# A change to a kernel

A Trainium2 kernel in Tile. Each change is traced through the code before it is run; then its result is given, and at the end why.

## The inputs

From the reference program:

~~~python
kernel_name = 'mk_gnn_ffn_d4_gnn_r16_22e692'
~~~

The reference program's inputs, by name, type and shape:

~~~text
x: float32 [3125, 256]
src: int32 [50000]
dst: int32 [50000]
edge_attr_256: float32 [50000, 256]
L0_gnn_W: float32 [256, 8, 32]
L0_gnn_att_src: float32 [8, 32]
L0_gnn_att_dst: float32 [8, 32]
L0_gnn_bias: float32 [256]
L0_ffn_gate_w: float32 [256, 16]
L0_ffn_gate_b: float32 [16]
L0_ffn_w1: float32 [16, 256, 512]
L0_ffn_b1: float32 [16, 512]
L0_ffn_w2: float32 [16, 512, 256]
L0_ffn_b2: float32 [16, 256]
L0_ffn_gamma: float32 [256]
L0_ffn_beta: float32 [256]
L1_gnn_W: float32 [8, 256, 32]
L1_gnn_a_src: float32 [8, 32]
L1_gnn_a_dst: float32 [8, 32]
L1_ffn_Wr: float32 [256, 8]
L1_ffn_br: float32 [8]
L1_ffn_W1: float32 [8, 256, 512]
L1_ffn_b1: float32 [8, 512]
L1_ffn_W2: float32 [8, 512, 256]
L1_ffn_b2: float32 [8, 256]
L1_ffn_gamma: float32 [256]
L1_ffn_beta: float32 [256]
L2_gnn_W1: float32 [256, 8, 32]
L2_gnn_a_src1: float32 [8, 32]
L2_gnn_a_dst1: float32 [8, 32]
L2_gnn_b1: float32 [256]
L2_gnn_W2: float32 [256, 1, 256]
L2_gnn_a_src2: float32 [1, 256]
L2_gnn_a_dst2: float32 [1, 256]
L2_gnn_b2: float32 [256]
L2_ffn_W_gat: float32 [256, 16]
L2_ffn_att_src: float32 [4, 4]
L2_ffn_att_dst: float32 [4, 4]
L2_ffn_b_gat: float32 [16]
L2_ffn_ln_gamma: float32 [16]
L2_ffn_ln_beta: float32 [16]
L2_ffn_W1: float32 [4, 256, 512]
L2_ffn_b1: float32 [4, 512]
L2_ffn_W2: float32 [4, 512, 256]
L2_ffn_b2: float32 [4, 256]
L2_ffn_edge_index: int32 [2, 65536]
L3_gnn_Wq: float32 [256, 256]
L3_gnn_bq: float32 [256]
L3_gnn_Wk: float32 [256, 256]
L3_gnn_bk: float32 [256]
L3_gnn_Wv: float32 [256, 256]
L3_gnn_bv: float32 [256]
L3_gnn_We: float32 [256, 256]
L3_gnn_Ws: float32 [256, 256]
L3_gnn_bs: float32 [256]
L3_ffn_Wr: float32 [256, 8]
L3_ffn_br: float32 [8]
L3_ffn_W1: float32 [8, 256, 256]
L3_ffn_b1: float32 [8, 256]
L3_ffn_g1: float32 [8, 256]
L3_ffn_be1: float32 [8, 256]
L3_ffn_m1: float32 [8, 256]
L3_ffn_v1: float32 [8, 256]
L3_ffn_W2: float32 [8, 256, 256]
L3_ffn_b2: float32 [8, 256]
L3_ffn_g2: float32 [8, 256]
L3_ffn_be2: float32 [8, 256]
L3_ffn_m2: float32 [8, 256]
L3_ffn_v2: float32 [8, 256]
L3_ffn_Wo: float32 [8, 256, 256]
L3_ffn_bo: float32 [8, 256]
~~~

## The kernel

This version passes the check below. Parts that the changes do not touch are left out, as marked.

~~~python
import math
from contextlib import ExitStack
import concourse.bass as bass
import concourse.tile as tile
from concourse import mybir
from concourse.masks import make_identity
from concourse._compat import with_exitstack
F32 = mybir.dt.float32
BF16 = mybir.dt.bfloat16
I32 = mybir.dt.int32
U32 = mybir.dt.uint32
AF = mybir.ActivationFunctionType
ALU = mybir.AluOpType
AX = mybir.AxisListType
PSUM = bass.MemoryType.PSUM
DRAM = bass.MemoryType.DRAM
P = 128
C = 256
KC = C // P
N = 3125
NT = 25
NP = NT * P
BIG = 1e30
G = 4
GW = 8
GB = 64
GV = 4
NB = 5
KH = 32
HB = 3
HN = 3
SLOTS = [5, 6, 7, 8, 8, 9, 9, 10, 10, 11, 11, 12, 13, 13, 14, 15, 16, 17, 18, 20, 23, 27, 31, 26, 5]
BINS = 2 * KH + 1
BLOCKS = [(b * 512, min(512, NP - b * 512)) for b in range((NP + 511) // 512)]
def pool_of(tc, **kw):
    return tc.tile_pool(reuse_waits="tile", **kw)
# ... lines 37 to 43 left out
class Kernel:
# ... lines 45 to 47 left out
        self.const = ctx.enter_context(pool_of(tc, name="const", bufs=1))
        self.dram = ctx.enter_context(pool_of(tc, name="dram", bufs=1, space=DRAM))
        c = self.const
        self.ident = c.tile([P, P], F32, name="ident")
# ... lines 52 to 54 left out
        self.row = c.tile([P, P], F32, name="row")
        nc.gpsimd.iota(self.row, pattern=[[1, P]], base=0, channel_multiplier=0, allow_small_or_imprecise_dtypes=True)
        self.part = c.tile([P, 1], F32, name="part")
        nc.gpsimd.iota(self.part, pattern=[[0, 1]], base=0, channel_multiplier=1, allow_small_or_imprecise_dtypes=True)
        self.node = c.tile([P, NT], F32, name="node")
        nc.gpsimd.iota(self.node, pattern=[[P, NT]], base=0, channel_multiplier=1, allow_small_or_imprecise_dtypes=True)
        self.before = c.tile([P, P], F32, name="before")
        nc.vector.tensor_scalar(self.before, self.row, self.part, None, op0=ALU.is_lt)
        self.after = c.tile([P, P], F32, name="after")
        nc.vector.tensor_scalar(self.after, self.row, self.part, None, op0=ALU.is_gt)
# ... lines 65 to 72 left out
        self.xs = c.tile([P, NT, C], F32, name="xs")
# ... lines 74 to 79 left out
        src = bass.AP(tensor=ap.tensor, offset=ap.offset, ap=[[0, P], [1, width]])
# ... lines 81 to 87 left out
        with pool_of(tc, name=name + "_l", bufs=1) as lp, pool_of(tc, name=name + "_p", bufs=1, space=PSUM) as pp:
# ... lines 89 to 96 left out
    def stats(self, pool, src, t0, n, name):
        nc = self.nc
        mv = pool.tile([P, n, 2], F32, name=name + "_mv", bufs=NT // n)
# ... lines 100 to 103 left out
        rs = pool.tile([P, n], F32, name=name + "_rs", bufs=NT // n)
# ... lines 105 to 107 left out
    def norm(self, pool, z):
        for t0 in range(0, NT, NB):
            mv, rs = self.stats(pool, self.xs, t0, NB, "ln")
# ... lines 111 to 113 left out
    def transposed(self, psum, z, zT, then=None):
# ... lines 115 to 125 left out
    def scatter(self, table, idx, in_, group):
        i = self.nc.gpsimd.indirect_dma_start(
            out=table, out_offset=bass.IndirectOffsetOnAxis(ap=idx, axis=0), in_=in_, in_offset=None)
        self.tc.declare_no_dep(i.ins, group=group, reason="every edge or node has a row of its own")
        self.tc.add_to_no_dep_group(group, i.ins)
        return i
    def edges_by_destination(self, name, src_ap, dst_ap, E, zc):
        nc, tc = self.nc, self.tc
        L = Edges()
        T = L.T = (E + P - 1) // P
# ... lines 136 to 143 stand in the diff
        with pool_of(tc, name="s0", bufs=1) as sp:
            L.tab = sp.tile([P, T, 3], I32, name="tab")
            dst = sp.tile([P, T], I32, name="dst")
            src = sp.tile([P, T], I32, name="src")
            if rest:
                nc.vector.memset(dst[96:, :], NP - 1)
                nc.vector.memset(src[96:, :], 0)
# ... lines 151 to 165 left out
            with pool_of(tc, name="sp0", bufs=1, space=PSUM) as pp:
# ... lines 167 to 176 left out
                L.wrong = self.const.tile([1, 1], I32, name="wrong")
                nc.vector.tensor_copy(L.wrong, total)
            r = nc.values_load(L.wrong[0:1, 0:1], min_val=0, max_val=P)
# ... lines 180 to 186 stand in the diff
            L.all = self.dram.tile([P, T, 3], I32, name=name + "_all")
            nc.sync.dma_start(out=L.all, in_=L.tab)
            with pool_of(tc, name="bp", bufs=1, space=PSUM) as pp:
                for _ in self.bounds(L, sp, pp, table, dstf):
# ... lines 191 to 196 left out
    def counting_sort(self, L, src, dst, dstf):
        nc, tc = self.nc, self.tc
        T, Ep, name = L.T, L.Ep, L.name
        table = self.dram.tile([Ep, 3], I32, name=name + "_table")
        with pool_of(tc, name="s1", bufs=1) as sp, pool_of(tc, name="s2", bufs=2) as wp:
# ... lines 202 to 233 left out
                po = pp.tile([32, 1], F32, name="po")
# ... lines 235 to 247 left out
                    hp = pp.tile([32, G, P], F32, name="hp", bufs=1)
# ... lines 249 to 292 left out
        def exchange(src, dst, h, flip, in_psum=False):
# ... lines 294 to 331 left out
    def sort_packed(self, name, src_ap, dst_ap, E, zc):
        nc, tc = self.nc, self.tc
        L = Edges()
        T = L.T = E // P
        L.Ep = E
        L.name, L.zc, L.group, L.heads = name, zc, GB, 4
        self.edge_tiles(L)
        with ExitStack() as scope:
# ... lines 340 to 357 left out
            L.table = self.dram.tile([P, T], F32, name=name + "_dst")
            nc.sync.dma_start(out=L.table, in_=dstf)
            L.sources = self.dram.tile([P, T], I32, name=name + "_src")
            nc.sync.dma_start(out=L.sources, in_=ij[:, 0, :])
        return L
    def sorted_bounds(self, L, sp, pp):
        dstf = sp.tile([P, L.T], F32, name="dstf3")
        self.nc.sync.dma_start(out=dstf, in_=L.table)
        yield from self.bounds(L, sp, pp, L.table, dstf)
# ... lines 367 to 374 stand in the diff
        nc.vector.memset(dnext, -5.0)
        nc.sync.dma_start(out=dnext[: P - 1, :], in_=L.table[1:, 0:1])
        self.marks(L, sp, dstf, dnext)
    def bounds(self, L, sp, pp, table, dstf):
        nc, tc, T, Ep = self.nc, self.tc, L.T, L.Ep
        heads = pp.tile([P, P], F32, name="heads")
        nc.tensor.transpose(heads, dstf[:, 0:1].to_broadcast([P, P]), self.ident)
# ... lines 382 to 388 left out
        at = sp.tile([P, NT], I32, name="at")
# ... lines 390 to 407 left out
        nc.vector.tensor_scalar(nxt, self.row, 1.0, self.part, op0=ALU.add, op1=ALU.is_equal)
# ... lines 409 to 422 left out
        nc.vector.scalar_tensor_tensor(dump, self.node, float(Ep), first, op0=ALU.add, op1=ALU.subtract)
# ... lines 424 to 438 left out
        nc, const, T, zc, name = self.nc, self.const, L.T, L.zc, L.name
        L.first = const.tile([P, NT], I32, name=name + "_first")
        L.end = const.tile([P, NT], I32, name=name + "_end")
        L.dst0 = const.tile([P, 1], I32, name=name + "_dst0")
        L.Z = self.dram.tile([L.Ep + NP, zc], F32, name=name + "_Z")
# ... lines 444 to 447 left out
    def mark_tiles(self, L, pool):
        T, name = L.T, L.name
        L.keep = pool.tile([P, T], F32, name=name + "_keep")
        L.cont = pool.tile([P, 1], F32, name=name + "_cont")
        NG = (T + L.group - 1) // L.group
        L.penG = pool.tile([P, NG * L.heads * (L.group + 1) + 1], F32, name=name + "_penG")
        L.CM = pool.tile([P, P], F32, name=name + "_CM")
        L.fix = pool.tile([P, 1], I32, name=name + "_fix")
        L.penL = pool.tile([8, P + 1], F32, name=name + "_penL")
    def chain_marks(self, L, sp, dstf):
        nc, tc, T = self.nc, self.tc, L.T
        GW, GH = L.group, L.heads
# ... lines 460 to 469 left out
        with pool_of(tc, name="cmp", bufs=1, space=PSUM) as pp:
# ... lines 471 to 487 left out
        nc, tc, T = self.nc, self.tc, L.T
# ... lines 489 to 497 left out
        S = self.S = Rows()
        const = self.const
        NR = HB + NT
        S.src = const.tile([P, S.total], I32, name="r_src")
        S.pen = const.tile([P, S.total], F32, name="r_pen")
        S.at = const.tile([P, len(S.groups)], I32, name="r_at")
        S.id = const.tile([P, NT], I32, name="r_id")
        S.to = const.tile([P, HN, HB * P], F32, name="r_to")
        S.of = const.tile([P, HB, HN, P], F32, name="r_of")
        S.head = const.tile([P, HB], F32, name="r_head")
        S.many = const.tile([P, HN], F32, name="r_many")
        S.penH = const.tile([8, HB * P + 1], F32, name="r_penH")
        S.bad = const.tile([1, 1], I32, name="r_bad")
# ... lines 511 to 520 left out
        nc.vector.tensor_scalar(real, self.node, float(N), None, op0=ALU.is_lt)
        data = new([P, NT, 3], "r_data")
# ... lines 523 to 537 left out
        after, ones = new([P, P], "r_after", BF16), new([P, P], "r_ones", BF16)
# ... lines 539 to 569 left out
        at = keep.rearrange("p b t -> p (b t)").rearrange("p (t b) -> p t b", b=BINS)
# ... lines 571 to 576 left out
        table = self.dram.tile([NP, 3], F32, name="r_table")
# ... lines 578 to 586 left out
        fb = NT - HN
        nh = n[:, fb:]
        nc.vector.tensor_scalar(S.many, nh, 0.0, None, op0=ALU.is_gt)
# ... lines 590 to 592 left out
        ps = pp.tile([P, 2, HN], F32, name="r_small", bufs=1)
# ... lines 594 to 613 left out
        of = pp.tile([P, HB, 3], F32, name="r_small", bufs=1)
# ... lines 615 to 617 left out
        row = new([P, HB, 3], "r_row")
# ... lines 619 to 628 left out
        nc.vector.tensor_scalar(S.head, part, 0.0, None, op0=ALU.is_equal)
# ... lines 630 to 663 left out
        ps = pp.tile([1, 1], F32, name="r_small", bufs=1)
# ... lines 665 to 687 left out
        nc, tc, T = self.nc, self.tc, L.T
        table = self.dram.tile([NP, L.zc], F32, name=tag + "_D")
# ... lines 690 to 692 left out
        with pool_of(tc, name=tag + "z", bufs=1) as sp:
# ... lines 694 to 706 left out
        with pool_of(tc, name=tag + "aw", bufs=2) as sp:
# ... lines 708 to 716 left out
        nc, tc, T, Ep = self.nc, self.tc, L.T, L.Ep
# ... lines 718 to 723 left out
        with pool_of(tc, name=tag + "k", bufs=1) as kp:
# ... lines 725 to 736 left out
                zT = sp.tile([P, KC, NP], F32, name="zT")
# ... lines 738 to 779 left out
    def weigh(self, L, carry, vp, pp, t, n, l, g, H, dh):
        nc = self.nc
        W = H * (dh + 1)
        vals = lambda x: x.rearrange("p n (h d) -> p n h d", h=H)
        flat = lambda x: x.rearrange("p h n -> p (h n)")
        heads = lambda x: x.rearrange("p (h d) -> p h d", h=H)
        prev = None
        if carry is None:
            nc.vector.memset(l[:, :, 0:1], -BIG)
        else:
            nc.vector.tensor_copy(l[:, :, 0:1], carry[1])
        if n < GW:
            nc.vector.memset(l[:, :, n + 1 :], -BIG)
        o = t // GW * 8 * (GW + 1)
        n1 = H * (GW + 1)
        f = vp.tile([P, n1], F32, name="f")
        m = vp.tile([P, H, GW + 1], F32, name="m")
        nc.vector.tensor_tensor_scan(f, L.penG[:, o : o + n1], flat(l), -BIG, op0=ALU.add, op1=ALU.max)
        nc.vector.tensor_tensor_scan(
            flat(m)[:, ::-1], L.penG[:, o + 1 : o + 1 + n1][:, ::-1], f[:, ::-1], -BIG, op0=ALU.add, op1=ALU.max)
        d = vp.tile([P, H, GW + 1], F32, name="d")
        nc.vector.tensor_tensor(d, l, m, ALU.subtract)
        e = pp.tile([P, H, GW + 1], F32, name="e", bufs=1)
        nc.scalar.activation(e, d, AF.Exp)
        nc.scalar.copy(g[:, :n, W:].rearrange("p n h -> p h n"), m[:, :, 1 : n + 1])
        if carry is not None:
            prev = vp.tile([P, W], F32, name="acc")
            nc.vector.tensor_tensor(heads(prev), heads(carry[0]), e[:, :, 0:1].to_broadcast([P, H, dh + 1]), ALU.mult)
        for j0 in range(0, n, GV):
            k = min(GV, n - j0)
            v = pp.tile([P, GV, W], F32, name="v", bufs=1)
            nc.vector.tensor_tensor(
                vals(v)[:, :k], vals(g[:, j0 : j0 + k, :W]),
                e[:, :, j0 + 1 : j0 + k + 1].rearrange("p h n -> p n h").unsqueeze(3).to_broadcast([P, k, H, dh + 1]), ALU.mult)
            for j in range(k):
                to = g[:, j0 + j, :W]
                if prev is None:
                    nc.vector.tensor_copy(to, v[:, j, :])
                else:
                    nc.vector.scalar_tensor_tensor(
                        to, prev, L.keep[:, t + j0 + j : t + j0 + j + 1], v[:, j, :], op0=ALU.mult, op1=ALU.add)
                prev = to
        return prev, m[:, :, n : n + 1]
# ... lines 823 to 828 left out
        with pool_of(tc, name=tag + "n", bufs=3) as np_, pool_of(tc, name=tag + "np", bufs=1, space=PSUM) as pp:
# ... lines 830 to 861 left out
    def join_chunks(self, L, tag, OUT, R, mR, H, dh):
# ... lines 863 to 866 left out
        with pool_of(tc, name=tag + "j", bufs=1) as sp, pool_of(tc, name=tag + "jp", bufs=1, space=PSUM) as pp:
            F = sp.tile([P, W + H], F32, name="fixrow")
# ... lines 869 to 902 left out
        def load(w):
            self.nc.sync.dma_start(out=w[:, :, :Fh], in_=ap.rearrange("(k p) f -> p k f", p=P))
        return load
    def add_to_x(self, t, v):
        self.nc.vector.tensor_tensor(self.xs[:, t, :], self.xs[:, t, :], v, ALU.add)
# ... lines 908 to 916 left out
        with pool_of(tc, name="g0", bufs=1) as sp:
# ... lines 918 to 927 left out
        with pool_of(tc, name="g1", bufs=1) as sp:
            def load(w):
                for k in range(KC):
                    nc.sync.dma_start(
                        out=w[:, k, :C].rearrange("p (h d) -> p h d", h=8),
                        in_=a["L1_gnn_W"][:, k * P : (k + 1) * P, :].rearrange("h p d -> p h d"))
# ... lines 934 to 939 left out
        with pool_of(tc, name="g2", bufs=1) as sp:
# ... lines 941 to 954 left out
    def gnn3_edges(self, L):
        nc, tc, a, T, Ep = self.nc, self.tc, self.a, L.T, L.Ep
        H, dh = 8, 32
# ... lines 958 to 963 left out
        with pool_of(tc, name="g3t", bufs=1) as sp, pool_of(tc, name="g3tp", bufs=2, space=PSUM) as pp:
# ... lines 965 to 978 left out
            zT = sp.tile([P, KC, NP], F32, name="zT")
# ... lines 980 to 997 left out
            self.transposed(pp, z, zT, project)
        with pool_of(tc, name="g3k", bufs=1) as kp:
            R = kp.tile([P, W], F32, name="R")
            mR = kp.tile([P, H], F32, name="mR")
            we = kp.tile([P, KC, C], F32, name="we")
# ... lines 1003 to 1008 stand in the diff
                pairs = [(t, j) for t in range(0, T, GW) for j in range(0, min(GW, T - t), 2)]
                at, proj = {}, {}
                def project(i):
# ... lines 1012 to 1014 left out
                    n = min(GW, T - t)
                    if j == 0:
                        at[t] = vp.tile([P, GW, C], F32, name="at", bufs=2)
# ... lines 1018 to 1065 left out
        self.E = self.dram.tile([E, C], F32, name="E")
# ... lines 1067 to 1122 left out
    def gnn3_rows(self):
# ... lines 1124 to 1129 left out
        with pool_of(tc, name="r3t", bufs=1) as sp, pool_of(tc, name="r3tp", bufs=2, space=PSUM) as pp:
# ... lines 1131 to 1140 left out
            zT = sp.tile([P, KC, NP], F32, name="zT")
            def project(t):
                o = sp.tile([P, 4, C], F32, name="qskv", bufs=3)
                for i in (0, 2):
                    ps = pp.tile([P, 2, C], F32, name=f"ps{i}")
                    for k in range(KC):
                        nc.tensor.matmul(ps, zT[:, k, t * P : (t + 1) * P], w[:, k, i : i + 2, :], start=(k == 0), stop=(k == KC - 1))
                    nc.vector.tensor_tensor(o[:, i : i + 2, :], ps, b[:, i : i + 2, :], ALU.add)
                nc.vector.tensor_tensor(o[:, 1, :], o[:, 1, :], self.xs[:, t, :], ALU.add)
# ... lines 1150 to 1158 stand in the diff
        bo = f3.tile([8, C], F32, name="bo")
        nc.sync.dma_start(out=bo, in_=a["L3_ffn_bo"])
        self.bn3 = []
        EC = 16
        for i in "12":
            cols = self.columns(f3, [a[f"L3_ffn_{x}{i}"] for x in ("b", "g", "be", "m", "v")], EC, "bn" + i)
            b_, ga, be, m_, v_ = (cols[:, j * EC : (j + 1) * EC] for j in range(5))
            nc.scalar.activation(v_, v_, AF.Sqrt, bias=self.eps3)
            nc.vector.reciprocal(v_, v_)
            nc.vector.tensor_tensor(v_, v_, ga, ALU.mult)
            nc.vector.tensor_tensor(b_, b_, m_, ALU.subtract)
            nc.vector.tensor_tensor(b_, b_, v_, ALU.mult)
# ... lines 1171 to 1184 stand in the diff
                self.gather(qh[:, t, :], row_of(QX), S.id[:, fb + t : fb + t + 1])
# ... lines 1186 to 1231 stand in the diff
                    for b_ in range(HB):
                        nc.tensor.transpose(ps[:, b_ * P : (b_ + 1) * P], mh[:, b_, :], self.ident)
                    self.mT = vp.tile([H, HB * P], F32, name="mT", bufs=1)
                    nc.scalar.copy(self.mT, ps)
# ... lines 1236 to 1246 left out
                def scale():
                    v = sums[:, :, :C].rearrange("p b (h d) -> p b h d", h=H)
                    nc.vector.tensor_tensor(v, v, ms.unsqueeze(3).to_broadcast([P, HB, H, dh]), ALU.mult)
                    w_ = sums[:, :, C : C + H]
                    nc.vector.tensor_tensor(w_, w_, ms, ALU.mult)
                def total(t):
                    ps = misc([P, C + 2 * H])
# ... lines 1254 to 1259 stand in the diff
                n, t0 = len(u), u[0]
                mv = mvs.pop(t0)
                hold = {}
                def root():
                    rs = hold["rs"] = vp.tile([P, 4], F32, name="rs")
                    hold["z"] = vp.tile([P, 4, C], F32, name="z4", bufs=1)
                    nc.scalar.activation(rs[:, :n], mv[:, :n, 1], AF.Sqrt, bias=self.eps5)
                def norm(j):
                    rs, z = hold["rs"], hold["z"]
# ... lines 1269 to 1303 stand in the diff
                    k = min(2, n - j0)
# ... lines 1305 to 1319 stand in the diff
                light = i >= HB
# ... lines 1321 to 1328 stand in the diff
                    else:
                        x = qx if t < fb else qh[:, t - fb, :]
                        nc.scalar.copy(q_, x[:, :C])
# ... lines 1332 to 1340 stand in the diff
                nc.vector.tensor_tensor(k_, k_, q_.unsqueeze(1).to_broadcast([P, n, C]), ALU.mult)
                l = vp.tile([P, H, GW + 1], F32, name="l")
# ... lines 1343 to 1345 left out
                nc.vector.tensor_tensor(ln, ln, S.pen[:, o : o + n].unsqueeze(1).to_broadcast([P, H, n]), ALU.add)
# ... lines 1347 to 1369 left out
                if was is not None:
# ... lines 1371 to 1373 left out
                    nc.vector.tensor_tensor(heads(scaled), heads(was), e0.unsqueeze(2).to_broadcast([P, H, dh]), ALU.mult)
                    old = vp.tile([P, H], F32, name="old")
# ... lines 1376 to 1382 stand in the diff
                for j, x in enumerate(terms):
                    nc.tensor.matmul(acc, self.ident, x, start=(j == 0), stop=(j == len(terms) - 1))
                if last and not light:
                    nc.scalar.copy(sums[:, i, :C], acc)
                    nc.scalar.copy(sums[:, i, C : C + H], den)
                    nc.scalar.copy(mh[:, i, :], m)
                    if i == HB - 1:
                        todo += many_join()
                elif last:
                    def finish(t=t, den=den, acc=acc):
                        u = unit_of[t]
                        r = vp.tile([P, H], F32, name="r")
                        nc.vector.tensor_scalar(r, den, 1e-16, None, op0=ALU.add)
                        nc.vector.reciprocal(r, r)
                        nc.vector.tensor_tensor(heads(ys), heads(acc), r.unsqueeze(2).to_broadcast([P, H, dh]), ALU.mult)
                        nc.vector.tensor_tensor(self.xs[:, t, :], self.xs[:, t, :], ys, ALU.add)
                        if u[0] not in mvs:
# ... lines 1400 to 1412 stand in the diff
        w = s.shape[2]
        mx = pool.tile([P, n, 8], F32, name=tag + "_mx")
# ... lines 1415 to 1450 left out
    def experts(self, E, F, load1, load2, func, b1, g, zT, acc, tag, beside):
        nc, tc = self.nc, self.tc
        FC = F // P
        with pool_of(tc, name=tag + "b", bufs=1) as bp, pool_of(tc, name=tag + "bp", bufs=1, space=PSUM) as bpp, \
                pool_of(tc, name=tag + "w", bufs=2) as wp, pool_of(tc, name=tag + "h", bufs=2) as hp, \
                pool_of(tc, name=tag + "wp", bufs=3, space=PSUM) as pp:
            work = beside(bp, bpp)
            for e in range(E):
                w1 = wp.tile([P, KC, F], F32, name="w1")
                w2 = wp.tile([P, FC, C], F32, name="w2")
                load1(e, w1)
                load2(e, w2)
                for b0, n in BLOCKS:
                    hT = hp.tile([P, FC, 512], F32, name="hT")
                    for f in range(FC):
                        ps = pp.tile([P, 512], F32, name="ps1")
                        for k in range(KC):
                            nc.tensor.matmul(ps[:, :n], w1[:, k, f * P : (f + 1) * P], zT[:, k, b0 : b0 + n], start=(k == 0), stop=(k == KC - 1))
                        nc.scalar.activation(hT[:, f, :n], ps[:, :n], func, bias=b1[:, e * FC + f : e * FC + f + 1])
                    for i in range(n // P):
                        t = b0 // P + i
                        po = pp.tile([P, C], F32, name="ps2")
                        for f in range(FC):
                            nc.tensor.matmul(po, hT[:, f, i * P : (i + 1) * P], w2[:, f, :], start=(f == 0), stop=(f == FC - 1))
                        nc.vector.scalar_tensor_tensor(acc[:, t, :], po, g(e, t), acc[:, t, :], op0=ALU.mult, op1=ALU.add)
                    for _ in range(6):
                        next(work, None)
            for _ in work:
                pass
# ... lines 1480 to 1504 left out
    def ffn0(self, beside):
        nc, tc, a = self.nc, self.tc, self.a
        E, F = 16, 512
# ... lines 1508 to 1516 left out
    def routed_experts(self, sp, z, ix, pr, beside):
        nc, tc, a = self.nc, self.tc, self.a
        E, F, TS = 16, 512, 256
        FC = F // P
# ... lines 1521 to 1595 left out
        NI = TS // P
# ... lines 1597 to 1650 left out
    def ffn1(self, beside):
        nc, tc, a = self.nc, self.tc, self.a
        E, F = 8, 512
        FC = F // P
# ... lines 1655 to 1681 left out
            def index(e, per, k, i0):
                t = sp.tile([P, 1], I32, name=f"idx{i0}_{e}_{k}")
                f = sp.tile([P, 1], F32, name=f"idf{i0}_{e}_{k}")
                nc.vector.tensor_scalar(f, ixf[:, 0, e : e + 1], float(per), float(k * P), op0=ALU.mult, op1=ALU.add)
                nc.vector.tensor_tensor(t, f, self.part, ALU.add)
                return t
# ... lines 1688 to 1713 left out
    def ffn2(self, L):
        nc, tc, a, T, Ep = self.nc, self.tc, self.a, L.T, L.Ep
        E, F, H, dh = 4, 512, 4, 4
        FC = F // P
# ... lines 1718 to 1724 left out
        with pool_of(tc, name="f2", bufs=1) as sp:
# ... lines 1726 to 1730 left out
            every = lambda i: rows[:, i, :].unsqueeze(1).to_broadcast([P, NT, S])
# ... lines 1732 to 1746 left out
            zT = sp.tile([P, KC, NP], F32, name="zT")
            with pool_of(tc, name="f2z", bufs=1) as zp, pool_of(tc, name="f2tp", bufs=3, space=PSUM) as pp:
# ... lines 1749 to 1751 left out
                def project(t):
                    ps = pp.tile([P, S + 2 * H], F32, name="hps")
                    for k in range(KC):
                        nc.tensor.matmul(ps, zT[:, k, t * P : (t + 1) * P], w[:, k, :], start=(k == 0), stop=(k == KC - 1))
                    nc.scalar.copy(vals(hs[:, t : t + 1, :W])[:, 0, :, :dh], ps[:, :S].rearrange("p (h d) -> p h d", h=H))
                    nc.vector.tensor_copy(hs[:, t, W:], ps[:, S : S + H])
                    nc.vector.tensor_copy(D[:, t, :H], ps[:, S + H :])
                self.transposed(pp, z, zT, project)
# ... lines 1760 to 1765 stand in the diff
                    tc.manual_schedule(engines={mybir.EngineType.DVE, mybir.EngineType.Activation}):
                ad = ep.tile([P, T, L.zc], F32, name="ad")
                self.spread(L, D, ad, H, "f2")
                units = [(e, b0, n) for e in range(E) for b0, n in BLOCKS]
                weights = {}
                def expert(e, b0, n):
# ... lines 1772 to 1778 left out
                    hT = wp.tile([P, FC, 512], F32, name="hT")
# ... lines 1780 to 1784 left out
                    for i in range(n // P):
                        po = pp.tile([P, C], F32, name="ps2")
# ... lines 1787 to 1792 left out
                        if i % 2 or i == n // P - 1:
                            at = b0 + i // 2 * 2 * P
# ... lines 1795 to 1873 left out
    def ffn3_edges(self):
        nc, tc, a = self.nc, self.tc, self.a
        E, EC = 8, 16
        with pool_of(tc, name="f3", bufs=1) as sp:
# ... lines 1878 to 1896 left out
            with pool_of(tc, name="f3w", bufs=2) as wp, pool_of(tc, name="f3h", bufs=2) as hp, \
                    pool_of(tc, name="f3wp", bufs=3, space=PSUM) as pp:
                for e in range(E):
# ... lines 1900 to 1904 left out
                    for b0, n in BLOCKS:
                        cur, at = zT, b0
                        for l in range(2):
                            hT = hp.tile([P, KC, 512], F32, name=f"hT{l}")
                            for f in range(KC):
# ... lines 1910 to 1912 left out
                                c0 = e * KC + f
                                nc.scalar.activation(hT[:, f, :n], ps[:, :n], AF.Relu, bias=bn[l][1][:, c0 : c0 + 1], scale=bn[l][0][:, c0 : c0 + 1])
                            cur, at = hT, 0
                        for i in range(n // P):
                            t = b0 // P + i
                            po = pp.tile([P, C], F32, name="ps2")
                            for k in range(KC):
# ... lines 1920 to 1961 stand in the diff
        nc.sync.dma_start(out=self.out[:full].rearrange("(t p) c -> p t c", p=P), in_=self.xs[:, : NT - 1, :])
        nc.sync.dma_start(out=self.out[full:], in_=self.xs[: N - full, NT - 1, :])
@with_exitstack
# ... lines 1965 to 1972 stand in the diff
            B = k.sort_packed("B", a["L2_ffn_edge_index"][0], a["L2_ffn_edge_index"][1], 65536, 4)
        k.ffn0(lambda sp, pp: k.sorted_bounds(B, sp, pp))
        k.gnn1(A)
        k.ffn1(lambda sp, pp: k.rows(A, a["src"], 50000, sp, pp))
        k.gnn2(A)
    k.ffn2(B)
    r = tc.nc.values_load(k.S.bad[0:1, 0:1], min_val=0, max_val=P)
    with tc.If(r > 0) as way:
        k.gnn3_edges(A)
# ... lines 1982 to 1990 stand in the diff
    import concourse.bacc as _bacc
    from concourse.bass_utils import run_bass_kernel_spmd as _run
# ... lines 1993 to 2003 left out
~~~

## The check

Each version is built for the chip and then run in the instruction-level simulator with its race detector on. The run must end, and the outputs must be finite and agree with the reference within bounds. A version can fail by a data race, a semaphore race, a deadlock, NaN or inf, wrong values, a read of memory that it has not written, or a refusal by the build. The simulator fills memory that was never written with NaN and refuses most reads of bytes that still belong to an earlier tile. Tile gives a tile its slot at its first write; tiles of one tag take their slots in the order in which the code first writes them, while other ready work may be reordered; a deadlock over slots is found when the kernel is built. The race detector takes semaphore waits and drains, with what follows from them, as order. Queue order serves between TensorE's matmuls and transposes, except in the row-tile case below; on another engine it does not order a compute instruction's write after an earlier compute instruction's read, whatever the distance. It also counts as data races, when nothing orders them, two engines on one PSUM bank and 32-partition quadrant, reads included; two matmuls from different row tiles of one tiling mode into one bank and quadrant; and two Pool instructions in which different Q7 cores both read or both write the same 16 partitions, the cores being counted from each operand's start partition. A wait on an engine's compute instruction covers its earlier compute instructions. Most reads of SBUF or PSUM bytes last written under another tensor's name are refused, padding included.

## Change 1, to the kernel above

~~~diff
--- before.py
+++ after.py
@@ -136,8 +136,8 @@
         Ep = L.Ep = T * P
         L.name, L.zc, L.group, L.heads = name, zc, GW, 8
         self.edge_tiles(L)
-        self.mark_tiles(L, self.const)
-        L.src = self.const.tile([P, T], I32, name=name + "_src")
+        self.mark_tiles(L, self.lists)
+        L.src = self.lists.tile([P, T], I32, name=name + "_src")
         L.firstf = self.const.tile([P, NT], F32, name=name + "_firstf")
         L.deg = self.const.tile([P, NT], F32, name=name + "_deg")
         full, rest = divmod(E, T)
@@ -180,7 +180,7 @@
             with tc.If(r > 0):
                 self.counting_sort(L, src, dst, dstf)
             nc.vector.tensor_copy(dstf, L.tab[:, :, 1])
-            table = self.dram.tile([P, T], F32, name=name + "_dst")
+            table = L.table = self.dram.tile([P, T], F32, name=name + "_dst")
             nc.sync.dma_start(out=table, in_=dstf)
             nc.vector.tensor_copy(L.src, L.tab[:, :, 0])
             nc.vector.tensor_copy(L.dst0, L.tab[:, 0, 1:2])
@@ -367,8 +367,6 @@
     def sorted_marks(self, L, pool, sp):
         nc = self.nc
         self.mark_tiles(L, pool)
-        L.src = pool.tile([P, L.T], I32, name=L.name + "_src")
-        nc.sync.dma_start(out=L.src, in_=L.sources)
         dstf = sp.tile([P, L.T], F32, name="dstf4")
         nc.sync.dma_start(out=dstf, in_=L.table)
         dnext = sp.tile([P, 1], F32, name="dnext")
@@ -1003,6 +1001,8 @@
             nc.sync.dma_start(out=we, in_=a["L3_gnn_We"].rearrange("(k p) f -> p k f", p=P))
             tab = kp.tile([P, T, 3], I32, name="tab")
             nc.sync.dma_start(out=tab, in_=L.all)
+            with pool_of(tc, name="g3m", bufs=1) as mp:
+                self.sorted_marks(L, kp, mp)
             rows = OUT[:Ep].rearrange("(p t) w -> p t w", p=P)
             with pool_of(tc, name="g3v", bufs=3) as vp, pool_of(tc, name="g3vp", bufs=1, space=PSUM) as pp, \
                     tc.manual_schedule(engines={mybir.EngineType.DVE, mybir.EngineType.Activation}):
@@ -1150,9 +1150,8 @@
                 nc.sync.dma_start(out=QX[t * P : (t + 1) * P], in_=o[:, :2, :])
                 nc.sync.dma_start(out=KV[t * P : (t + 1) * P], in_=o[:, 2:, :])
             self.transposed(pp, z, zT, project)
-        f3 = self.f3 = self.tc_scope.enter_context(pool_of(tc, name="f3", bufs=1))
-        self.zT3 = f3.tile([P, KC, NP], F32, name="zT")
-        self.g3 = f3.tile([P, NT, 8], F32, name="g")
+        scope = ExitStack()
+        f3 = scope.enter_context(pool_of(tc, name="f3", bufs=1))
         wr = f3.tile([P, KC, 8], F32, name="gw")
         nc.sync.dma_start(out=wr, in_=a["L3_ffn_Wr"].rearrange("(k p) e -> p k e", p=P))
         br = self.bcast_row(f3, a["L3_ffn_br"], 8, "gb")
@@ -1171,14 +1170,15 @@
             nc.vector.tensor_tensor(b_, b_, be, ALU.add)
             self.bn3.append((v_, b_))
         fb = NT - HN
-        order = list(range(HB)) + [HB + t for t in [fb - 1] + list(range(fb, NT)) + list(range(fb - 2, -1, -1))]
+        units = [list(range(t, t + 4)) for t in range(0, fb - 2, 4)] + [[fb - 2, fb - 1], [NT - 1, fb], [fb + 1]]
+        order = [HB + t for u in units[:-3] for t in u] + list(range(HB)) + [HB + t for u in units[-3:] for t in u]
         steps = [(i, s0, n, g) for i in order for g, (i_, s0, n) in enumerate(S.groups) if i_ == i]
         pairs = [(q, j) for q, (_, _, n, _) in enumerate(steps) for j in range(0, n, 2)]
         first_pair = [pairs.index((q, 0)) for q in range(len(steps))]
-        units = [[0]] + [list(range(t, t + 4)) for t in range(1, NT, 4)]
         unit_of = {t: u for u in units for t in u}
         M0 = -0.1 * BIG
         with pool_of(tc, name="r3v", bufs=2) as vp, pool_of(tc, name="r3vp", bufs=2, space=PSUM) as pp, \
+                pool_of(tc, name="r3w", bufs=4) as wp, pool_of(tc, name="r3h", bufs=2) as hp, \
                 tc.manual_schedule(engines={mybir.EngineType.DVE, mybir.EngineType.Activation, mybir.EngineType.PE, mybir.EngineType.Pool}):
             qh = vp.tile([P, HN, 2 * C], F32, name="qh", bufs=1)
             for t in range(HN):
@@ -1186,46 +1186,50 @@
             sums = vp.tile([P, HB, C + 2 * H], F32, name="many", bufs=1)
             mh = vp.tile([P, HB, H], F32, name="manym", bufs=1)
             tot = vp.tile([P, HN, C + 2 * H], F32, name="tot", bufs=1)
-            got, todo, done, mvs = {}, [], set(), {}
-            qs = pp.tile([P, 2, C], F32, name="qs", bufs=1)
-            accs = pp.tile([P, 2, C], F32, name="accs", bufs=1)
+            got, todo, done, mvs, joined = {}, [], set(), {}, set()
+            qa = pp.tile([P, 2, C], F32, name="qa", bufs=1)
+            q_, acc_ = qa[:, 0, :], qa[:, 1, :]
             small = pp.tile([P, 512], F32, name="small", bufs=1)
             n1 = H * (GW + 1)
             es = [small[:, i * n1 : (i + 1) * n1].rearrange("p (h n) -> p h n", h=H) for i in range(2)]
             ms = small[:, 2 * n1 : 2 * n1 + HB * H].rearrange("p (b h) -> p b h", h=H)
             ys = small[:, C:]
-            turns = dict(q=0)
-            misc = lambda shape: pp.tile(shape, F32, name=f"misc{shape[0]}_{shape[-1]}_{len(shape)}", tag="misc")
+            misc = lambda shape: pp.tile(shape, F32, name=f"misc{shape[0]}_{shape[-1]}_{len(shape)}", tag="misc", bufs=1)
             def fetch(q):
                 if q >= len(steps):
                     return
                 i, s0, n, g = steps[q]
                 kv = vp.tile([P, GW, 2, C], F32, name="kv", bufs=3)
-                e = vp.tile([P, GW, C], F32, name="e_", bufs=3)
+                e = vp.tile([P, GW, C], F32, name="e_", bufs=2)
                 qx = None
                 if s0 == 0 and HB <= i < HB + fb:
-                    qx = vp.tile([P, 2 * C], F32, name="qx", bufs=3)
+                    qx = vp.tile([P, 2 * C], F32, name="qx", bufs=2)
                     self.gather(qx, row_of(QX), S.id[:, i - HB : i - HB + 1])
                 self.gather(e[:, :n, :].rearrange("p n c -> p (n c)"), self.E, S.at[:, g : g + 1])
                 for j in range(n):
                     o = S.start[i] + s0 + j
                     self.gather(kv[:, j].rearrange("p i c -> p (i c)"), row_of(KV), S.src[:, o : o + 1])
                 got[q] = kv, e, qx
-            copies = {}
+            copies, room = {}, [0.0]
             def ahead(p):
                 if p >= len(pairs):
                     return
                 q, j = pairs[p]
                 n = min(2, steps[q][2] - j)
-                pe = pp.tile([P, 2, C], F32, name="pe", bufs=3)
+                pe = pp.tile([P, 2, C], F32, name="pe", bufs=2)
                 nc.scalar.copy(pe[:, :n, :], got[q][1][:, j : j + n, :])
                 copies[p] = pe
             def add(q, j):
                 n = min(2, steps[q][2] - j)
+                room[0] += n * 1.05
+                while slots and room[0] > 0:
+                    room[0] -= slot()
+                if not slots:
+                    room[0] = 0.0
                 p = first_pair[q] + j // 2
                 kv = got[q][0][:, j : j + n]
                 nc.vector.tensor_tensor(kv, kv, copies.pop(p)[:, :n, :].unsqueeze(2).to_broadcast([P, n, 2, C]), ALU.add)
-                ahead(p + 3)
+                ahead(p + 2)
             def many_join():
                 def turn():
                     ps = misc([H, HB * P])
@@ -1254,6 +1258,7 @@
                     for b_ in range(HB):
                         nc.tensor.matmul(ps, S.of[:, b_, t, :], sums[:, b_, :], start=(b_ == 0), stop=(b_ == HB - 1))
                     nc.scalar.copy(tot[:, t, :], ps)
+                    joined.add(t)
                     nc.vector.tensor_scalar(tot[:, t, C + H :], tot[:, t, C + H :], S.many[:, t : t + 1], M0, op0=ALU.add, op1=ALU.max)
                 return [turn, chain, back, scale] + [lambda t=t: total(t) for t in range(HN)]
             def next_layer(u):
@@ -1269,35 +1274,38 @@
                     if j == 0:
                         nc.vector.reciprocal(rs[:, :n], rs[:, :n])
                     nc.vector.tensor_scalar(
-                        z[:, j, :], self.xs[:, t0 + j, :], mv[:, j, 0:1], rs[:, j : j + 1], op0=ALU.subtract, op1=ALU.mult)
+                        z[:, j, :], self.xs[:, u[j], :], mv[:, j, 0:1], rs[:, j : j + 1], op0=ALU.subtract, op1=ALU.mult)
                 def turn(j):
                     z = hold["z"]
                     ps = misc([P, KC, P])
                     for k in range(KC):
                         nc.tensor.transpose(ps[:, k, :], z[:, j, k * P : (k + 1) * P], self.ident)
-                    nc.scalar.copy(self.zT3[:, :, (t0 + j) * P : (t0 + j + 1) * P], ps)
+                    if j == 0:
+                        hold["zT"] = vp.tile([P, KC, 4 * P], F32, name="zT3", bufs=3)
+                    nc.scalar.copy(hold["zT"][:, :, j * P : (j + 1) * P], ps)
                 def logits():
                     ps = misc([P, 4, H])
                     for j in range(n):
                         for k in range(KC):
                             nc.tensor.matmul(
-                                ps[:, j, :], self.zT3[:, k, (t0 + j) * P : (t0 + j + 1) * P], wr[:, k, :], start=(k == 0), stop=(k == KC - 1))
-                    nc.vector.tensor_tensor(self.g3[:, t0 : t0 + n, :], ps[:, :n, :], br.unsqueeze(1).to_broadcast([P, n, H]), ALU.add)
+                                ps[:, j, :], hold["zT"][:, k, j * P : (j + 1) * P], wr[:, k, :], start=(k == 0), stop=(k == KC - 1))
+                    hold["g"] = g = vp.tile([P, 4, H], F32, name="g4", bufs=3)
+                    nc.vector.tensor_tensor(g[:, :n, :], ps[:, :n, :], br.unsqueeze(1).to_broadcast([P, n, H]), ALU.add)
                 def soft():
-                    g = self.g3[:, t0 : t0 + n, :]
+                    g = hold["g"][:, :n, :]
                     m = hold["m"] = vp.tile([P, 4], F32, name="gm")
                     nc.vector.tensor_reduce(m[:, :n], g, AX.X, ALU.max)
                     nc.vector.tensor_tensor(g, g, m[:, :n].unsqueeze(2).to_broadcast([P, n, H]), ALU.subtract)
                     nc.scalar.activation(g, g, AF.Exp)
                 def soft2():
-                    g, m = self.g3[:, t0 : t0 + n, :], hold["m"]
+                    g, m = hold["g"][:, :n, :], hold["m"]
                     nc.vector.tensor_reduce(m[:, :n], g, AX.X, ALU.add)
                     nc.vector.reciprocal(m[:, :n], m[:, :n])
                     nc.vector.tensor_tensor(g, g, m[:, :n].unsqueeze(2).to_broadcast([P, n, H]), ALU.mult)
                 def weights():
                     ps = misc([H, 4, P])
                     for j in range(n):
-                        nc.tensor.transpose(ps[:, j, :], self.g3[:, t0 + j, :], self.ident)
+                        nc.tensor.transpose(ps[:, j, :], hold["g"][:, j, :], self.ident)
                     gT = hold["gT"] = vp.tile([H, 4, P], F32, name="gT", bufs=1)
                     nc.scalar.copy(gT[:, :n, :], ps[:, :n, :])
                 def bias(j0):
@@ -1305,15 +1313,87 @@
                     ps = misc([P, 2, C])
                     for j in range(k):
                         nc.tensor.matmul(ps[:, j, :], hold["gT"][:, j0 + j, :], bo, start=True, stop=True)
-                    x = self.xs[:, t0 + j0 : t0 + j0 + k, :]
-                    nc.vector.tensor_tensor(x, x, ps[:, :k, :], ALU.add)
+                    for j in range(k):
+                        self.add_to_x(u[j0 + j], ps[:, j, :])
                 return [root] + [lambda j=j: norm(j) for j in range(n)] + [lambda j=j: turn(j) for j in range(n)] + \
-                    [logits, soft, soft2, weights] + [lambda j=j: bias(j) for j in range(0, n, 2)]
+                    [logits, soft, soft2, weights] + [lambda j=j: bias(j) for j in range(0, n, 2)] + \
+                    [lambda: slots.extend(experts(u, hold))]
+            slots, behind, later, weights_of = [], [], [], {}
+            E = 8
+            def load(i):
+                if i >= len(units) * E // 2 or i in weights_of:
+                    return
+                weights_of[i] = []
+                for e in (i * 2 % E, i * 2 % E + 1):
+                    w = wp.tile([P, 3, KC, C], F32, name="w")
+                    for k, x in enumerate(("W1", "W2", "Wo")):
+                        nc.sync.dma_start(out=w[:, k], in_=a["L3_ffn_" + x][e].rearrange("(k p) f -> p k f", p=P))
+                    weights_of[i].append(w)
+            def experts(u, hold):
+                n = len(u) * P
+                at = units.index(u) * E // 2
+                for pair in range(E // 2):
+                    es_ = (2 * pair, 2 * pair + 1)
+                    h = {}
+                    def product(e, l, f, pair=pair, h=h):
+                        if l == 0 and f == 0:
+                            load(at + pair + e % 2)
+                        w = weights_of[at + pair][e % 2]
+                        if f == 0:
+                            h[e, l] = hp.tile([P, KC, 4 * P], F32, name=f"hT{l}")
+                        x = hold["zT"] if l == 0 else h[e, 0]
+                        ps = pp.tile([P, 4 * P], F32, name="fp", bufs=3)
+                        for k in range(KC):
+                            nc.tensor.matmul(ps[:, :n], w[:, l, k, f * P : (f + 1) * P], x[:, k, :n], start=(k == 0), stop=(k == KC - 1))
+                        return ps
+                    def relu(ps, e, l, f, h=h):
+                        c = e * KC + f
+                        nc.scalar.activation(h[e, l][:, f, :n], ps[:, :n], AF.Relu, bias=self.bn3[l][1][:, c : c + 1], scale=self.bn3[l][0][:, c : c + 1])
+                    def result(e, j0, pair=pair, h=h):
+                        w = weights_of[at + pair][e % 2]
+                        ps = pp.tile([P, 4 * P], F32, name="fp", bufs=3)
+                        for j in range(j0, min(j0 + 2, len(u))):
+                            for k in range(KC):
+                                nc.tensor.matmul(
+                                    ps[:, (j - j0) * C : (j - j0 + 1) * C], h[e, 1][:, k, j * P : (j + 1) * P], w[:, 2, k, :],
+                                    start=(k == 0), stop=(k == KC - 1))
+                        return ps
+                    def weigh(ps, e, j0):
+                        for j in range(j0, min(j0 + 2, len(u))):
+                            x = self.xs[:, u[j], :]
+                            nc.vector.scalar_tensor_tensor(
+                                x, ps[:, (j - j0) * C : (j - j0 + 1) * C], hold["g"][:, j, e : e + 1], x, op0=ALU.mult, op1=ALU.add)
+                        if e == E - 1 and j0 + 2 >= len(u):
+                            later.extend(u)
+                    for l in range(2):
+                        for e in es_:
+                            for f in range(KC):
+                                yield n / 512 * 1.75, lambda e=e, l=l, f=f, g=product: g(e, l, f), lambda ps, e=e, l=l, f=f, g=relu: g(ps, e, l, f)
+                    for e in es_:
+                        for j0 in range(0, len(u), 2):
+                            yield min(2, len(u) - j0) * 0.87, lambda e=e, j0=j0, g=result: g(e, j0), lambda ps, e=e, j0=j0, g=weigh: g(ps, e, j0)
+            def slot():
+                cost, make, read = slots.pop(0)
+                behind.append((make(), read))
+                if len(behind) > 2:
+                    ps, read = behind.pop(0)
+                    read(ps)
+                return cost
+            def results_out():
+                while later:
+                    t = later.pop(0)
+                    n = min(P, N - t * P)
+                    i = nc.gpsimd.indirect_dma_start(
+                        out=self.out, out_offset=bass.IndirectOffsetOnAxis(ap=S.id[:n, t : t + 1], axis=0),
+                        in_=self.xs[:n, t, :], in_offset=None)
+                    tc.declare_no_dep(i.ins, group="r_out", reason="every node has a row of its own")
+                    tc.add_to_no_dep_group("r_out", i.ins)
+            load(0)
             fetch(0)
             fetch(1)
-            for p in range(3):
+            for p in range(2):
                 ahead(p)
-            m = den = acc = before = q_ = None
+            m = den = acc = before = None
             added = 0
             for st, (i, s0, n, g_) in enumerate(steps):
                 kv, e_, qx = got[st]
@@ -1321,8 +1401,6 @@
                 t = i - HB
                 last = s0 + n == S.sizes[i]
                 if s0 == 0:
-                    q_ = qs[:, turns["q"] % 2, :]
-                    turns["q"] += 1
                     if not light:
                         for j in range(HN):
                             nc.tensor.matmul(q_, S.to[:, j, i * P : (i + 1) * P], qh[:, j, :C], start=(j == 0), stop=(j == HN - 1))
@@ -1332,9 +1410,11 @@
                         nc.scalar.copy(self.xs[:, t, :], x[:, C:])
                     m = den = acc = before = None
                     if light and t >= fb:
-                        assert len(todo) <= 1 or t > fb
+                        assert joined == set(range(HN))
                         m, den, before = tot[:, t - fb, C + H :], tot[:, t - fb, C : C + H], tot[:, t - fb, :C]
                 fetch(st + 2)
+                results_out()
+                room[0] += 1.5
                 for j in range(added, n, 2):
                     add(st, j)
                 k_ = kv[:, :n, 0, :]
@@ -1376,7 +1456,7 @@
                     nc.vector.tensor_tensor(old, den, e0, ALU.mult)
                     nc.vector.tensor_tensor(new, new, old, ALU.add)
                 den = new
-                acc = accs[:, st % 2, :]
+                acc = acc_
                 terms = [kv[:, j, 1, :] for j in range(n)]
                 if was is not None:
                     terms.insert(0, scaled)
@@ -1400,13 +1480,23 @@
                             mvs[u[0]] = vp.tile([P, 4, 2], F32, name="mv", bufs=3)
                         st_ = vp.tile([P, 6], F32, name="st")
                         nc.vector.bn_stats(st_, self.xs[:, t, :])
-                        nc.vector.bn_aggr(mvs[u[0]][:, t - u[0], :], st_)
+                        nc.vector.bn_aggr(mvs[u[0]][:, u.index(t), :], st_)
                         done.add(t)
                         if done.issuperset(u):
                             todo.extend(next_layer(u))
                     todo.insert(0, finish)
-            while todo:
-                todo.pop(0)()
+            while todo or slots or behind:
+                if todo:
+                    todo.pop(0)()
+                for _ in range(2):
+                    if slots:
+                        slot()
+                if behind and not slots and not todo:
+                    ps, read = behind.pop(0)
+                    read(ps)
+                if len(later):
+                    results_out()
+        scope.close()
     def top2(self, pool, s, E, g, tag):
         nc = self.nc
         n = s.shape[1]
@@ -1760,6 +1850,8 @@
                 nc.sync.dma_start(out=HT.rearrange("(t p) c -> p t c", p=P), in_=hs)
             with pool_of(tc, name="f2m", bufs=1) as mp:
                 self.sorted_marks(L, sp, mp)
+                L.src = sp.tile([P, T], I32, name=L.name + "_src")
+                nc.sync.dma_start(out=L.src, in_=L.sources)
             with pool_of(tc, name="f2e", bufs=1) as ep, pool_of(tc, name="f2v", bufs=2) as vp, \
                     pool_of(tc, name="f2w", bufs=2) as wp, pool_of(tc, name="f2wp", bufs=3, space=PSUM) as pp, \
                     pool_of(tc, name="f2fp", bufs=1, space=PSUM) as fp, \
@@ -1920,42 +2012,6 @@
                                 nc.tensor.matmul(po, cur[:, k, i * P : (i + 1) * P], w[2][:, k, :], start=(k == 0), stop=(k == KC - 1))
                             nc.vector.scalar_tensor_tensor(
                                 self.xs[:, t, :], po, g[:, t, e : e + 1], self.xs[:, t, :], op0=ALU.mult, op1=ALU.add)
-    def ffn3_rows(self):
-        nc, tc, a = self.nc, self.tc, self.a
-        E = 8
-        with pool_of(tc, name="f3w", bufs=1) as wp, pool_of(tc, name="f3h", bufs=2) as hp, \
-                pool_of(tc, name="f3wp", bufs=3, space=PSUM) as pp:
-            w = wp.tile([P, E, 3, KC, C], F32, name="w")
-            for e in range(E):
-                for i, x in enumerate(("W1", "W2", "Wo")):
-                    nc.sync.dma_start(out=w[:, e, i], in_=a["L3_ffn_" + x][e].rearrange("(k p) f -> p k f", p=P))
-            for t0 in list(range(NT - 4, 0, -4)) + [0]:
-                m = 4 if t0 else 1
-                for e in range(E):
-                    cur, at, n = self.zT3, t0 * P, m * P
-                    for l in range(2):
-                        hT = hp.tile([P, KC, 512], F32, name=f"hT{l}")
-                        for f in range(KC):
-                            ps = pp.tile([P, 512], F32, name="ps1")
-                            for k in range(KC):
-                                nc.tensor.matmul(ps[:, :n], w[:, e, l, k, f * P : (f + 1) * P], cur[:, k, at : at + n], start=(k == 0), stop=(k == KC - 1))
-                            c0 = e * KC + f
-                            nc.scalar.activation(hT[:, f, :n], ps[:, :n], AF.Relu, bias=self.bn3[l][1][:, c0 : c0 + 1], scale=self.bn3[l][0][:, c0 : c0 + 1])
-                        cur, at = hT, 0
-                    for i in range(m):
-                        t = t0 + i
-                        po = pp.tile([P, C], F32, name="ps2")
-                        for k in range(KC):
-                            nc.tensor.matmul(po, cur[:, k, i * P : (i + 1) * P], w[:, e, 2, k, :], start=(k == 0), stop=(k == KC - 1))
-                        nc.vector.scalar_tensor_tensor(
-                            self.xs[:, t, :], po, self.g3[:, t, e : e + 1], self.xs[:, t, :], op0=ALU.mult, op1=ALU.add)
-                for t in range(t0, t0 + m):
-                    n = min(P, N - t * P)
-                    i = nc.gpsimd.indirect_dma_start(
-                        out=self.out, out_offset=bass.IndirectOffsetOnAxis(ap=self.S.id[:n, t : t + 1], axis=0),
-                        in_=self.xs[:n, t, :], in_offset=None)
-                    tc.declare_no_dep(i.ins, group="r_out", reason="every node has a row of its own")
-                    tc.add_to_no_dep_group("r_out", i.ins)
     def store(self):
         full = N // P * P
         nc = self.nc
@@ -1965,8 +2021,8 @@
 def tile_kernel(ctx: ExitStack, tc: tile.TileContext, a, out):
     k = Kernel(tc, ctx, a, out)
     k.start_features(50000)
-    A = k.edges_by_destination("A", a["src"], a["dst"], 50000, 8)
-    with pool_of(tc, name="z", bufs=1) as zp:
+    with pool_of(tc, name="lists", bufs=1) as k.lists, pool_of(tc, name="z", bufs=1) as zp:
+        A = k.edges_by_destination("A", a["src"], a["dst"], 50000, 8)
         k.z = zp.tile([P, NT, C], F32, name="z")
         with pool_of(tc, name="s4", bufs=1) as k.sort_pool, pool_of(tc, name="sortp", bufs=1, space=PSUM) as k.sort_psum:
             k.gnn0(A)
@@ -1982,9 +2038,7 @@
         k.ffn3_edges()
         k.store()
     with way.Else():
-        with ExitStack() as k.tc_scope:
-            k.gnn3_rows()
-            k.ffn3_rows()
+        k.gnn3_rows()
 _OUT = ((N, C), "float32")
 def kernel(**inputs):
     import numpy as _np
~~~

### Trace

**Step 1. The hunks in order.**
- `edges_by_destination`: the marks and `L.src` move from `const` to a new pool `lists`. `L.table` now names the sorted DRAM destination table.
- `sorted_marks`: no longer makes or loads `L.src`.
- `gnn3_edges`: calls `self.sorted_marks(L, kp, mp)` inside pool `g3m`.
- `gnn3_rows` head: pool `f3` is opened through a local ExitStack; `zT3` and `g3` go.
- Order and `units` are rewritten; new pools `r3w` (bufs=4) and `r3h` (bufs=2).
- PSUM: `qa` replaces `qs` and `accs`, `misc` has 1 buffer, `pe` 2, new `fp` 3. SBUF `e_` and `qx` have 2.
- `add` drains `slots` by a budget. `many_join` records `joined`. `next_layer` uses per-unit `zT3` and `g4` tiles.
- New functions `load`, `experts`, `slot`, `results_out`. `acc = acc_` drops the alternation. The tail drains `todo`, `slots`, `behind` and `later`.
- `ffn2` loads `L.src` after `sorted_marks`. `ffn3_rows` is removed. `tile_kernel` opens `lists` around the middle phases.

**Step 2. Do the moved lists reach their readers?** `k.lists` is bound by the `with` before `edges_by_destination` runs. Its pool closes before `k.ffn2(B)`. A's marks are used later only in `gnn3_edges`, which remakes them from `L.table`, and that is now set by `table = L.table = ...` and written by `nc.sync.dma_start(out=table, in_=dstf)`. For B, `ffn2` makes `L.src` in `sp` and fills it from `L.sources`, written in `sort_packed`. In `gnn3_edges` sources can come from `tab`, loaded from `L.all`; whether the omitted body still names `L.src` is not printed. Nothing here is shown broken.

**Step 3. Do the PSUM banks fit?** `qa` is 2·256·4 = 2048 bytes, one bank. `small` 1, `misc` 1, `pe` 2, `fp` 3. The sum is 1+1+1+2+3 = 8, which is all of them and no more. `fp` is 512 fp32, one bank each.

**Step 4. Can `q_` and `acc_` share a bank?** The Trainium skill's PSUM page says a `first_mm` clears the bits of the bank, not its data. The `q_` group is three consecutive matmuls, closed before the `acc` group starts, so no open partial sum loses bits. Different engines on the bank are one tile, `qa`, and dependencies are serialized per bank. The single `acc_` requires `finish`, which reads `acc`, to be traced before the next step's `acc` matmul. The pops of `todo` stand in lines 1347 to 1369, left out, so this stays undecided.

**Step 5. Units and order.** fb = 25−3 = 22. `range(0, 20, 4)` gives [0..3], [4..7], [8..11], [12..15], [16..19]; then [20,21], [24,22], [23]. That is eight units covering 25 tiles once. The many rows come after tile 19, then 20, 21, 24, 22, 23. `assert joined == set(range(HN))` at t=24 needs seven join tasks popped, behind up to 16 tasks of unit [16..19]. The pop rate is unseen.

**Step 6. Weight slots.** Each `w` is 3·2·256·4 = 6144 bytes, four of them 24576. `load(0)` fills two. At pair p, even e finds p already present; odd e calls `load(p+1)`, taking the slots of pair p−1. All matmuls of p−1 were traced by then, because `make()` runs when the slot is popped. The last index asked for is 32, and `i >= len(units) * E // 2` with 8·8//2 = 32 returns. The rotation has no cycle.

**Step 7. Is each `hT` written before the matmul that reads it?** `behind.append((make(), read))` runs the matmuls at once, and only afterwards `if len(behind) > 2` pops the entry two places older. So at slot s, make(s) is traced first, then read(s−2). Number a pair's slots: 0 and 1 are e0, l=0, f=0/1; 2 and 3 are e1, l=0; 4 and 5 are e0, l=1; 6 and 7 are e1, l=1.
- Slot 4 reads `h[e0, 0]`, needing relu 0 and 1. Relu 1 was traced at the end of slot 3. Good.
- Slot 6 needs relu 2 and 3; relu 3 came at the end of slot 5. Good.
- Unit of four: results are 8 and 9 for e0, 10 and 11 for e1. Slot 8 needs relu 4 and 5, the latter at the end of 7. Slot 10 needs 6 and 7, the latter at the end of 9. Good.

**Step 8. The same with a short unit.** For u = [20,21], `range(0, len(u), 2)` yields only j0=0, so slot 8 is e0's result and slot 9 is e1's. After slot 8 the popped read is relu 6, and `behind` holds 7 and 8. Slot 9 calls `result(e1, 0)`: its loop reads `h[e, 1][:, k, j * P : (j + 1) * P]` for k=0 and k=1. The k=1 half is written only by relu 7, `h[e, l][:, f, :n]` with f=1. Relu 7 is popped after make(9). Does anything flush it sooner? `slot` is the only place that takes from `behind` while slots remain; the tail's extra pop requires `not slots`. The budget in `add` changes when slots run, not their relation to `behind`. The lag carries evenly across pairs, so leftovers do not help.

The tile `h[e1, 1]` took its place by relu 6's write to half 0. Half 1 then holds bytes of the earlier `hT1` tile in that buffer (`hp` has two), not data of this tile. The PE read is traced before the write, so dependency tracking gives no read-after-write edge, only the reverse. The same occurs in every pair of [20,21], [24,22] and [23].

**Step 9. Remaining places.** `weigh` at e=7 extends `later` only after the last accumulate, since `j0 + 2 >= len(u)` picks the final chunk. `results_out` reads `xs[:n, t, :]` with n = min(128, 3125−128t), 53 for t=24. `bias` adds through `add_to_x`, one PSUM operand per instruction, legal for VectorE. `u.index(t)` handles [24,22], and `norm` uses `u[j]`. `zT3` is 4096 bytes, three deep; removing `zT3` and `g3` frees 25600+800 bytes, and `r3h` takes 16384. The SBUF total cannot be formed.

**Step 10. Weighing.** The step 8 fault is independent of scheduling and occurs wherever the Else branch runs, the branch this rewrite serves. The undecided matters (`todo` rate with `acc_`, the assertion) rest on unseen lines. The forecast is that the second expert's result matmul in the first two-tile unit reads half 1 of `hT1` while it still belongs to an earlier tile, and is refused.

Verdict before the run: it reads memory that it has not written, or goes out of bounds (chance of passing: 5 in 100).

### Result

The version read memory that it had not written, or went out of bounds.

~~~text
RuntimeError: Attempt to read data for sbuf tensor hT1_50747 (id: 5763) accessed memory that's potentially conflicting with
  - hT1_50206 (line 1343, id: 5690)
~~~

## Trying a fix

Step 8 found this fault. The message fits it: `hT1_50747` (id 5763) would be step 8's `h[e1, 1]`, and `hT1_50206` (id 5690) the earlier `hT1` tile still owning half 1. A repair must trace relu 7 before make(9); a shorter lag in `slot` covers every unit.

~~~diff
--- before.py
+++ after.py
@@ -1376,5 +1376,5 @@
                 cost, make, read = slots.pop(0)
                 behind.append((make(), read))
-                if len(behind) > 2:
+                if len(behind) > 1:
                     ps, read = behind.pop(0)
                     read(ps)
~~~

With a lag of one, read(s-1) is traced at the end of slot s, so relu 7 precedes slot 9 in two-tile and one-tile units; slots 4, 6, 8 and 10 keep their order. At most two `fp` tiles are pending, below its three buffers. What remains open is the unprinted rate of `todo`: the `joined` assertion evidently held during the build, but `finish` against the single `acc_` and the three `zT3` tiles could still hide a second fault. Chance of passing: 82 in 100.

The patched version passed the check.

The pass confirms that with `if len(behind) > 1` no unit reads `hT1` before both relus are written; the patched version was not run on a chip. It cures the fault, since relu 7 is now written before slot 9's matmuls. It gives up one slot of lag in the four-tile units as well, which did not need it. Shortening the lag only for units of one or two tiles would keep that, but the first such slot would have to pop two entries: with the `if` and its one pop per slot, a lag that already stands at two stays at two. That variant was not run.

## Why change 1 failed

The deciding rule is the check's own: most reads of bytes that still belong to an earlier tile are refused. And the dependency that Tile draws for a read can only point back to a write that is already in the program. Before the change `ffn3_rows` wrote both `hT` halves before the product that read them, with no delayed reads. A chip would compute wrong values too: by the failing version's own order the product uses the earlier tile's activations for half of the contraction. That outcome was not run.

The trace in hindsight. Steps 7 and 8 decided it, and their recounted order holds: four-tile units are safe, shorter ones are not. Steps 2, 4 and 5 left doubts on unprinted lines: the edge body's use of `L.src`, the order of `finish` against the single `acc_`, and the assertion at t=24. The patched version keeps those lines and passed, so the build raised no assertion and the simulator found no fault in what it ran. Whether it ran the edge branch is not printed. The SBUF total, not formed in step 9, also fits. The trace named no second fault, and none showed.

To carry over. When a software pipeline delays the instruction that evacuates each product, count the slots between every producer and its consumer for the shortest unit as well as the full one, and note whether the delayed read is written before or after the next product.
